# A change to a kernel

A Trainium2 kernel in raw Bass. Each change is traced through the code before it is run; then its result is given, and at the end why.

## The inputs

From the reference program:

~~~python
kernel_name = 'mk_seq_postln_d2_jaxref_r8_4a9e5d'
~~~

The reference program's inputs, by name, type and shape:

~~~text
L0_attn_x: float32 [2, 1024, 128]
L0_attn_Wq: float32 [128, 128]
L0_attn_Wk: float32 [128, 128]
L0_attn_Wv: float32 [128, 128]
L0_ffn_router_w: float32 [128, 8]
L0_ffn_w1: float32 [8, 128, 512]
L0_ffn_b1: float32 [8, 512]
L0_ffn_w2: float32 [8, 512, 128]
L0_ffn_b2: float32 [8, 128]
L1_attn_Wq: float32 [128, 16, 64]
L1_attn_Wkv_down: float32 [128, 32]
L1_attn_Wk_up: float32 [32, 16, 64]
L1_attn_Wv_up: float32 [32, 16, 64]
L1_attn_Wout: float32 [16, 64, 128]
L1_ffn_gate_w: float32 [8, 128]
L1_ffn_gate_b: float32 [8]
L1_ffn_w1: float32 [8, 512, 128]
L1_ffn_b1: float32 [8, 512]
L1_ffn_w2: float32 [8, 128, 512]
L1_ffn_b2: float32 [8, 128]
~~~

## The kernel

This version passes the check below. Parts that the changes do not touch are left out, as marked.

~~~python
from contextlib import ExitStack
import concourse.bass as bass
from concourse import mybir
ALU = mybir.AluOpType
ACT = mybir.ActivationFunctionType
AX = mybir.AxisListType
F32 = mybir.dt.float32
F16 = mybir.dt.float16
BF16 = mybir.dt.bfloat16
I32 = mybir.dt.int32
P = 128
D = 128
EPS = 1e-5
NEG = -1e38
KB = 4
def build(nc, x_tok_d, x_t_d, wq0, wk0, wv0_t, router, w1a_d, b1a_d, w2a_d, b2a_d,
# ... lines 17 to 20 left out
    S = T // B
    NT = T // P
    NS = S // P
    E = router.shape[1]
# ... lines 25 to 27 left out
    H, HD, LD = wq1_t.shape[1], wq1_t.shape[0], wkv.shape[1]
    G = H * LD // P
    HG = H // G
    CAP = max(round(T / E), 4)
    TILES = (E * CAP // P, NT + E - 1)
    SCALE0, SCALE1 = float(D) ** -0.5, float(HD) ** -0.5
    ctx = ExitStack()
    with ctx:
        def sb(name, shape, dt=F32):
            return ctx.enter_context(nc.sbuf_tensor(name, shape, dt))
        def sem(name):
            return ctx.enter_context(nc.semaphore(name))
        x0 = sb("x0", [P, NT, D])
        xt = sb("xt", [P, T])
        pre = sb("pre", [P, NT, D])
        xa_gate = sb("xa_gate", [P, NT, D + 1])
        xa = xa_gate[:, :, 0:D]
        xb = sb("xb", [P, NT, D])
        stats = sb("stats", [P, NT, 6])
# ... lines 47 to 53 stand in the diff
        tile_no = cf[:, 3 * P:3 * P + TILES[1] * E].rearrange("p (t e) -> p t e", e=E)
        more_cols = 3 * P + TILES[1] * E
        half = cf[:, more_cols:more_cols + NT]
# ... lines 57 to 62 stand in the diff
        low_row = cb[:, 5 * P:6 * P]
        ones_f = sb("ones_f", [1, P])
        w1 = sb("w1", [P, E, W1])
        w2 = sb("w2", [P, E, FC, D])
        b2 = sb("b2", [1, E, D])
        rt = sb("rt", [P, 2, E])
        gb = sb("gb", [1, E])
        wsm = sb("wsm", [P, 3, P])
        wkv_s = sb("wkv_s", [P, 4, LD])
        wqk = sb("wqk", [P, H * LD])
        wvo = sb("wvo", [P, G, D])
        psum = ctx.enter_context(nc.psum_tensor("psum", [P, 8, 512], F32))
        rows_d = [nc.dram_tensor("rows0", [T, D + 1], F32, kind="Internal").ap(),
# ... lines 76 to 81 stand in the diff
        s_heads = sem("head_weights_in")
        s_rows = [sem("rows0_stored"), sem("rows1_stored")]
        s_alone = sem("alone_stored")
        def load_experts(eng, layer):
            w1_d, b1_d, w2_d, b2_d = ((w1a_d, b1a_d, w2a_d, b2a_d), (w1b_d, b1b_d, w2b_d, b2b_d))[layer]
            eng.dma_start(w1[:, :, 0:F], w1_d.rearrange("e d f -> d e f")).then_inc(s_w[layer], 16)
            eng.dma_start(w1[:, :, F:W1], b1_d.rearrange("p (e c) -> p e c", c=FC)).then_inc(s_w[layer], 16)
            for e in range(E):
                eng.dma_start(w2[:, e], w2_d[e].rearrange("(c p) d -> p c d", p=P)).then_inc(s_w[layer], 16)
            eng.dma_start(b2[:], b2_d.rearrange("(o e) d -> o e d", o=1)).then_inc(s_w[layer], 16)
        EXPERT_LOADS = 16 * (3 + E)
# ... lines 93 to 101 stand in the diff
                dve.wait_ge(self.bn, t + 1)
                dve.bn_aggr(mv[:, t, :], stats[:, t, :]).then_inc(self.stats, 1)
            def root(self, pool, c):
                ts = slice(c * KB, (c + 1) * KB)
                pool.wait_ge(self.stats, KB * (c + 1))
                pool.tensor_scalar(var[:, ts], mv[:, ts, 1], EPS, None, ALU.add).then_inc(self.var, 1)
                pool.wait_ge(self.var, c + 1)
                pool.tensor_tensor(rstd[:, ts], var[:, ts], half[:, ts], ALU.pow).then_inc(self.rstd, 1)
            def apply(self, dve, c):
                dve.wait_ge(self.rstd, c + 1)
                for t in range(c * KB, (c + 1) * KB):
                    dve.tensor_scalar(self.dst[:, t, :], self.src[:, t, :], mv[:, t, 0:1], rstd[:, t:t + 1],
                                      ALU.subtract, ALU.mult).then_inc(self.done, 1)
# ... lines 115 to 123 left out
        cnt = sb("cnt", [P, NT, E])
        count = sb("count", [P, NT])
        full = sb("full", [P, NT, NT])
        nth = sb("nth", [P, NT])
# ... lines 128 to 134 stand in the diff
        table = sb("table", [P, max(TILES)], I32)
        owner = sb("owner", [1, max(TILES)], I32)
# ... lines 137 to 143 stand in the diff
        xr = sb("xr", [P, 512])
        class Route:
            def __init__(self, layer, norm, bank):
                self.layer, self.norm, self.bank = layer, norm, bank
                self.tiles = TILES[layer]
                (self.tr, self.trc, self.lg, self.ch, self.pick, self.cnt, self.cntd, self.dif, self.ex, self.gate,
                 self.hot, self.sum, self.table) = (sem(f"r{layer}_{n}") for n in (
# ... lines 151 to 153 left out
            def turn(self, pe, c):
                pe.wait_ge(self.norm.done, KB * (c + 1))
                if c >= 1:
                    pe.wait_ge(self.cntd, c)
                for t in range(KB):
                    mm = pe.transpose(psum[:, self.bank, t * P:(t + 1) * P], self.norm.dst[:, c * KB + t, :], ident)
                mm.then_inc(self.tr, 1)
            def copy(self, act, c):
                act.wait_ge(self.tr, c + 1)
                if c >= 1:
                    act.wait_ge(self.lg, c)
                nc.scalar.copy(xr[:], psum[:, self.bank, :]).then_inc(self.trc, 1)
# ... lines 166 to 174 left out
            def step(self, dve, ins):
                self.n += 1
                ins.then_inc(self.ch, 1)
                dve.wait_ge(self.ch, self.n)
            def choose(self, dve, c):
# ... lines 180 to 190 left out
                if self.layer == 0:
                    dve.tensor_tensor(soft[:, ts], lg[:, ts], wide(top[:, ts]), ALU.subtract).then_inc(self.dif, 1)
# ... lines 193 to 196 left out
            def tally(self, pe, c):
                pe.wait_ge(self.pick, c + 1)
                at = 2 * P
# ... lines 200 to 214 left out
            def settle(self, dve, c):
                ts = slice(c * KB, (c + 1) * KB)
                at = 2 * P
# ... lines 218 to 220 left out
                dve.tensor_tensor(cnt[:, ts], psum[:, self.bank, at:at + KB * E].rearrange("p (t e) -> p t e", e=E),
                                  pick[:, ts], ALU.mult).then_inc(self.cntd, 1)
                if self.layer == 0:
                    dve.wait_ge(self.ex, c + 1)
                    self.step(dve, dve.tensor_reduce(den_r[:, ts], soft[:, ts], AX.X, ALU.add))
                    dve.reciprocal(xa_gate[:, ts, D], den_r[:, ts]).then_inc(self.gate, 1)
# ... lines 227 to 245 left out
                self.step(dve, dve.scalar_tensor_tensor(high[:, ts], over[:, ts], float(E * held - 1), high[:, ts],
                                                        ALU.add, ALU.add))
                self.high_rows(dve, ts, KB)
            def high_rows(self, dve, ts, n):
                k = self.tiles
                self.step(dve, dve.tensor_tensor(in_tile[:, ts, 0:k],
                                                 tile_no[:, 0:k, 0].unsqueeze(1).broadcast_to((P, n, k)),
                                                 high[:, ts].unsqueeze(2).broadcast_to((P, n, k)), ALU.is_equal))
                dve.tensor_scalar(hot_high[:, ts, 0:k], in_tile[:, ts, 0:k], code_p, None, ALU.mult)
                dve.tensor_tensor(hot_high[:, ts, k:2 * k], in_tile[:, ts, 0:k],
                                  code_t[:, ts].unsqueeze(2).broadcast_to((P, n, k)), ALU.mult).then_inc(self.hot, n)
            def sum_table(self, pe):
                k = self.tiles
                pe.wait_ge(self.hot, NT * (1 + self.layer))
# ... lines 260 to 263 left out
            def take_table(self, dve):
                k = self.tiles
                dve.wait_ge(self.sum, 1)
                self.step(dve, dve.tensor_scalar(table_f[:, 0:k], psum[:, self.bank, k:2 * k], float(P), float(T),
                                                 ALU.mult, ALU.add))
                dve.tensor_tensor(table[:, 0:k], table_f[:, 0:k], psum[:, self.bank, 0:k], ALU.add
                                  ).then_inc(self.table, 1)
            def settle_all(self, dve):
# ... lines 272 to 291 stand in the diff
                self.step(dve, dve.tensor_copy(owner[:], own_f[:]))
        GROUPS = NT // KB
        def groups_due(i, lag):
            c, r = divmod(i - lag - (KB - 1), KB)
            return [c] if r == 0 and 0 <= c < GROUPS else []
# ... lines 297 to 300 left out
        alone = Norm("alone", xb, src=xa, src_ready=norm0.done)
        norm2 = Norm("n2", xa)
        route1 = Route(1, norm2, 4)
        routes = (route0, route1)
# ... lines 305 to 311 stand in the diff
                    return c2.enter_context(nc.sbuf_tensor(name, shape, dt))
                qk = sb2("qk", [P, P])
                qt = sb2("qt", [P, T])
                v = sb2("v", [P, NT, D])
                prob = sb2("prob", [P, 2, S])
                prob_t = sb2("prob_t", [P, 2, NS, P])
                m = sb2("m", [P, NT])
# ... lines 319 to 325 stand in the diff
                s_sc, s_m, s_nm, s_exp, s_tr, s_trc, s_o, s_oc = (sem("a0_" + n) for n in (
                    "scored", "max", "neg_max", "exp", "turned", "turned_copied", "out", "out_taken"))
# ... lines 328 to 348 stand in the diff
                    sp.dma_start(hw[:, :, P:P + LD], wku_t).then_inc(s_heads, 16)
                    sp.dma_start(hw[:, :, P + LD:P + 2 * LD], wvu_t).then_inc(s_heads, 16)
                    sp.dma_start(hw[:, :, P + 2 * LD:], wout).then_inc(s_heads, 16)
                    load_experts(sp, 0)
                    for c in range(GROUPS):
                        sp.wait_ge(route.gate, c + 1)
# ... lines 355 to 366 stand in the diff
                        for c in groups_due(i, 4):
                            if c < GROUPS - 1:
# ... lines 369 to 375 stand in the diff
                        mm = pe.matmul(psum[:, t // KB, (t % KB) * D:(t % KB + 1) * D], xt[:, t * P:(t + 1) * P],
                                       wsm[:, 2, :], start=True, stop=True)
                        if t % KB == KB - 1:
                            mm.then_inc(s_v, 1)
# ... lines 380 to 382 left out
                                  start=True, stop=True).then_inc(s_qt, 1)
                    def scores(i):
                        b, r = divmod(i, NS)
                        if i == 0:
# ... lines 387 to 392 stand in the diff
                        for c in range(0, w, 512):
                            k = min(512, w - c)
                            last = c + k == w
                            dst = psum[:, 2 * (i % 2) + c // 512, 0:k]
# ... lines 397 to 399 left out
                    def turn(i):
                        r = i % NS
                        pe.wait_ge(s_exp, i + 1)
# ... lines 403 to 410 left out
                    def weigh(i):
                        b, r = divmod(i, NS)
                        pe.wait_ge(s_trc, first[i + 1])
                        if i >= 1:
                            pe.wait_ge(norm.pre, i)
                        for j in range(r + 1):
# ... lines 417 to 434 stand in the diff
                            scores(i + 1)
                        if 1 <= i <= NT:
                            weigh(i - 1)
                        if i < NT:
                            turn(i)
                        for c in groups_due(i, 3):
                            route.turn(pe, c)
                        for c in groups_due(i, 4):
# ... lines 443 to 453 stand in the diff
                                       psum[:, c, :].rearrange("p (t d) -> p t d", d=D)).then_inc(s_vc, 1)
                    def exponentials(i):
                        w = (i % NS + 1) * P
# ... lines 457 to 459 left out
                        nc.scalar.activation(prob[:, i % 2, 0:w],
                                             psum[:, 2 * (i % 2):2 * (i % 2) + 2, :].rearrange("p a n -> p (a n)")[:, 0:w],
                                             ACT.Exp, bias=nm[:, i:i + 1], scale=SCALE0,
                                             accum_out=den[:, i:i + 1]).then_inc(s_exp, 1)
                    def copy_turned(i):
                        r = i % NS
                        for c in range(r // KB + 1):
# ... lines 467 to 471 left out
                            nc.scalar.copy(prob_t[:, i % 2, c * KB:c * KB + k, :],
# ... lines 473 to 475 left out
                    for i in range(TURNS):
                        if i < NT:
                            copy_turned(i)
                        if i + 1 < NT:
                            exponentials(i + 1)
                        for c in groups_due(i, 3):
# ... lines 482 to 494 stand in the diff
                        dve.wait_ge(s_qt, c + 1)
                        dve.tensor_copy(qt[:, c * 512:(c + 1) * 512], psum[:, 4 + c, :]).then_inc(s_qtc, 1)
                    def row_max(i):
                        w = (i % NS + 1) * P
                        dve.wait_ge(s_sc, i + 1)
                        dve.tensor_reduce(m[:, i:i + 1], psum[:, 2 * (i % 2):2 * (i % 2) + 2, :].rearrange(
                            "p a n -> p (a n)")[:, 0:w], AX.X, ALU.max).then_inc(s_m, 1)
                        dve.wait_ge(s_m, i + 1)
                        dve.tensor_scalar(nm[:, i:i + 1], m[:, i:i + 1], -SCALE0, None, ALU.mult).then_inc(s_nm, 1)
                    def take(i):
                        dve.wait_ge(s_exp, i + 1)
# ... lines 506 to 508 left out
                        dve.scalar_tensor_tensor(pre[:, i, :], psum[:, 6, 0:D], rden[:, i:i + 1],
                                                 x0[:, i, :], ALU.mult, ALU.add).then_inc(norm.pre, 1)
                        norm.take(dve, i)
                    row_max(0)
                    for i in range(TURNS):
                        if i + 1 < NT:
# ... lines 515 to 534 stand in the diff
            W = (D + 1, D)[layer]
            c3 = ExitStack()
            with c3, nc.Block() as block:
                def sb3(name, shape, dt=F32):
                    return c3.enter_context(nc.sbuf_tensor(f"f{layer}_{name}", shape, dt))
                def sm(name):
                    return sem(f"f{layer}_{name}")
# ... lines 542 to 546 left out
                summed = sb3("summed", [P, UN, D])
                normed = sb3("normed", [P, UN, D])
                bn = sb3("bn", [P, UN, 6])
# ... lines 550 to 553 left out
                idx_out = sb3("idx_out", [P, UN], I32)
                s_in = [sm(f"rows_in{w}") for w in range(UN)]
                s_out = [sm(f"scattered{w}") for w in range(UN)]
                (s_clear, s_ix, s_keep, s_tr, s_trc, s_w1, s_h, s_ra, s_rb, s_y, s_pre, s_bn, s_st, s_var, s_root, s_norm) = (
# ... lines 558 to 563 stand in the diff
                    return not isinstance(t, int) or t >= n
                def nth_of(t, k, off):
                    return t // UN if k is None else k + off // UN
                def expert_of(eng, t, k, off):
                    if layer == 0:
                        return t * P // CAP if k is None else (UN * P // CAP) * k + (off * P) // CAP
                    at = owner[0:1, t:t + 1] if k is None else owner[0:1, bass.ds(UN * k + off, 1)]
                    return eng.value_load(at, min_val=0, max_val=E - 1)
                def over_tiles(eng, body):
                    stop = UN * ((tiles - 4) // UN)
# ... lines 574 to 578 left out
                    for t in range(stop, tiles):
                        body(t, None, t)
                @block.gpsimd
                def _(pool):
                    last_token = pool.to_reg(T - 1)
                    def gather(w):
                        pool.indirect_dma_start(
                            rows[:, w, :], None, rows_d[layer], bass.IndirectOffsetOnAxis(ap=idx_in[:, w:w + 1], axis=0),
# ... lines 587 to 593 left out
                    pool.wait_ge(s_rows[layer], 16 * GROUPS)
# ... lines 595 to 597 left out
                    if layer == 0:
                        alone.root(pool, GROUPS - 1)
                        pool.wait_ge(s_alone, 16 * GROUPS)
# ... lines 601 to 604 left out
                    def step(t, k, off):
                        w = off % UN
                        if later(t, 1):
                            if there(t + UN):
                                pool.wait_ge(s_ix, t + UN + 1)
                                pool.wait_ge(s_keep, t + 1)
                            if later(t, 2):
                                pool.wait_ge(s_norm, t - 1)
                            take_root(t - 1, (w - 1) % UN)
                        else:
                            pool.wait_ge(s_ix, UN + 1)
                            pool.wait_ge(s_keep, 1)
                        if there(t + UN):
                            gather(w)
                        if later(t, 2):
                            scatter((w - 2) % UN)
                    over_tiles(pool, step)
                    pool.wait_ge(s_norm, tiles - 1)
                    take_root(tiles - 1, (tiles - 1) % UN)
                    scatter((tiles - 2) % UN)
                    pool.wait_ge(s_norm, tiles)
                    scatter((tiles - 1) % UN)
                    for w in range(UN):
                        pool.wait_ge(s_out[w], 16 * len(range(w, tiles, UN)))
                if layer == 0:
                    @block.sync
                    def _(sp):
# ... lines 632 to 637 stand in the diff
                        if later(t, 2):
                            pe.wait_ge(s_trc, t - 1)
                        pe.transpose(psum[:, off % 2, 0:P], rows[:, off % UN, 0:D], ident).then_inc(s_tr, 1)
                    def hidden(t, k, off):
# ... lines 642 to 644 left out
                        if later(t, 2):
                            pe.wait_ge(s_ra, t - 1)
                            pe.wait_ge(s_rb, t - 1)
# ... lines 648 to 652 left out
                    def out(t, k, off):
# ... lines 654 to 656 left out
                        pe.wait_ge(s_rb, t + 1)
                        if later(t, 2):
                            pe.wait_ge(s_pre, t - 1)
                        dst_y = psum[:, 6 + par, 0:D]
# ... lines 661 to 668 left out
                    def step(t, k, off):
                        if there(t + 1):
                            hidden(t + 1, k, off + 1)
                        if there(t + 2):
# ... lines 673 to 678 stand in the diff
                        act.wait_ge(s_tr, t + 1)
                        if later(t, 2):
                            act.wait_ge(s_h, t - 1)
                        nc.scalar.copy(rows_t[:, off % 2, :], psum[:, off % 2, 0:P]).then_inc(s_trc, 1)
                        if later(t, UN):
                            act.wait_ge(s_pre, t - UN + 1)
                        nc.scalar.copy(keep[:, off % UN, :], rows[:, off % UN, :]).then_inc(s_keep, 1)
                    def choose(t, k, off):
                        e = expert_of(act, t, k, off)
                        nc.scalar.copy(w1_now[:, off % UN:off % UN + 1, :], w1[:, bass.ds(e, 1), :]).then_inc(s_w1, 1)
                    def relu(t, k, off):
                        par = off % 2
                        if later(t, 2):
                            act.wait_ge(s_ra, t - 1)
                            act.wait_ge(s_rb, t - 1)
# ... lines 694 to 701 left out
                    act.wait_ge(s_w[layer], EXPERT_LOADS)
# ... lines 703 to 708 left out
                    def step(t, k, off):
                        if there(t + 1):
                            relu(t + 1, k, off + 1)
                        if there(t + 2):
                            copy_rows(t + 2, k, off + 2)
# ... lines 714 to 719 stand in the diff
                        par = off % 2
                        dve.wait_ge(s_h, t + 1)
                        if later(t, 2):
                            dve.wait_ge(s_y, t - 1)
                        for c in (1, 3):
                            ins = dve.tensor_scalar(hid[:, par, c, :],
                                                    psum[:, 3 + 2 * par, (c // 2) * P:(c // 2 + 1) * P],
                                                    w1_now[:, off % UN, F + c:F + c + 1], 0.0, ALU.add, ALU.max)
                        ins.then_inc(s_rb, 1)
                    def column(k, off):
                        return table[:, off:off + 1] if k is None else table[:, bass.ds(UN * k + off, 1)]
                    def index_in(t, k, off):
                        if later(t, UN):
                            dve.wait_ge(s_tr, t - UN + 1)
                        dve.tensor_scalar(idx_in[:, off % UN:off % UN + 1], column(k, off), 1.0, None, ALU.mult
                                          ).then_inc(s_ix, 1)
                    def add_up(t, k, off):
                        w = off % UN
                        y = psum[:, 6 + off % 2, 0:D]
# ... lines 739 to 742 left out
                        if layer == 0:
                            dve.scalar_tensor_tensor(summed[:, w, :], y, keep[:, w, D:D + 1], keep[:, w, 0:D],
                                                     ALU.mult, ALU.add).then_inc(s_pre, 1)
                        else:
                            dve.tensor_tensor(summed[:, w, :], y, keep[:, w, :], ALU.add).then_inc(s_pre, 1)
                        dve.wait_ge(s_pre, t + 1)
                        dve.bn_stats(bn[:, w, :], summed[:, w, :]).then_inc(s_bn, 1)
                        dve.wait_ge(s_bn, t + 1)
                        dve.tensor_scalar(idx_out[:, w:w + 1], column(k, off), 1.0, None, ALU.mult)
                        dve.bn_aggr(mean[:, w, :], bn[:, w, :]).then_inc(s_st, 1)
                        dve.wait_ge(s_st, t + 1)
                        dve.tensor_scalar(var_e[:, w:w + 1], mean[:, w, 1:2], EPS, None, ALU.add).then_inc(s_var, 1)
                    def apply(t, k, off):
                        w = off % UN
                        dve.wait_ge(s_root, t + 1)
                        dve.tensor_scalar(normed[:, w, :], summed[:, w, :], mean[:, w, 0:1], root[:, w:w + 1],
                                          ALU.subtract, ALU.mult).then_inc(s_norm, 1)
                    dve.wait_ge(route.table, 1)
# ... lines 761 to 768 left out
                    def step(t, k, off):
                        if there(t + UN):
                            index_in(t + UN, k, off + UN)
                        if there(t + 1):
                            relu(t + 1, k, off + 1)
                        if later(t, 1):
                            apply(t - 1, k, off - 1)
                        add_up(t, k, off)
                    over_tiles(dve, step)
                    apply(tiles - 1, None, tiles - 1)
        def attend1(src, dst):
            c2 = ExitStack()
            with c2:
                def sb2(name, shape, dt=F32):
                    return c2.enter_context(nc.sbuf_tensor("a1_" + name, shape, dt))
                def sm(name):
                    return sem("a1_" + name)
# ... lines 786 to 789 left out
                with ExitStack() as c3, nc.Block() as block:
# ... lines 791 to 799 left out
                    def _(pool):
                        pool.memset(latv[:, :, 2 * LD:2 * LD + 2], 1.0).then_inc(s_one, 1)
                    @block.tensor
                    def _(pe):
# ... lines 804 to 829 left out
                    def _(act):
                        for c in range(GROUPS):
                            cols = slice(c * GC, (c + 1) * GC)
                            act.wait_ge(s_tr, c + 1)
                            nc.scalar.copy(xt[:, cols], psum[:, c % 2, :]).then_inc(s_trc, 1)
                            for j in range(NJ):
# ... lines 836 to 840 left out
                                nc.scalar.copy(hi, psum[:, 2 + n % 4, :]).then_inc(s_ph, 1)
                            act.wait_ge(s_v, c + 1)
                            hi, ps = by_token(c)
                            nc.scalar.copy(hi[:, :, 0:LD], ps).then_inc(s_vh, 1)
                    @block.vector
                    def _(dve):
                        def split(c):
                            cols = slice(c * GC, (c + 1) * GC)
                            for j in range(NJ):
                                n = NJ * c + j
                                dve.wait_ge(s_ph, n + 1)
                                if j == 0:
                                    for r in (1, 3):
                                        rs = slice(r * LD, (r + 1) * LD)
                                        ins = dve.tensor_tensor(lat[rs, cols], psum[rs, 2 + n % 4, :], lat[rs, cols],
                                                                ALU.subtract)
                                else:
                                    if c >= 2 and j == 1:
                                        dve.wait_ge(s_st[c % 2], 32 * (c // 2))
                                    ins = dve.tensor_tensor(ql[:, c % 2, j - 1, :], psum[:, 2 + n % 4, :],
# ... lines 861 to 864 left out
                            dve.tensor_tensor(hi[:, :, LD:2 * LD], ps, hi[:, :, 0:LD], ALU.subtract).then_inc(s_vl, 1)
# ... lines 866 to 868 left out
                    def _(sp):
                        for c in range(GROUPS):
                            sp.dma_start(src[:, c * KB:(c + 1) * KB, :], by_group(x2_d, c)).then_inc(s_got[c], 16)
                        load_experts(sp, 1)
                        for c in range(GROUPS):
                            sp.wait_ge(s_pl, NJ * (c + 1))
# ... lines 875 to 877 left out
                        for s in s_st:
                            sp.wait_ge(s, 16 * GROUPS)
                with ExitStack() as c3, nc.Block() as block:
# ... lines 881 to 918 left out
                    def _(sp):
                        def load(u, w, h):
                            if not early(u, UN):
                                sp.wait_ge(s_sc, NG * (u - UN + 1))
                            b = w % B
                            for r in range(4):
                                sp.dma_start(q[r * LD:(r + 1) * LD, w, :],
                                             q_d[r // 2][bass.ds(h * LD, LD), b * S:(b + 1) * S]).then_inc(s_q[w], 16)
                        over_units(sp, load)
                    @block.tensor
                    def _(pe):
                        def max_piece(u, w, turns, n):
# ... lines 931 to 936 left out
                            done = c + wd == (i + 1) * P
# ... lines 938 to 943 left out
                        def score(u, w, g, bank):
# ... lines 945 to 949 left out
                            at = 0
                            for j in groups[g]:
                                lo = j * P
                                while lo < S:
                                    k = min(S - lo, 512 - at % 512)
                                    if at // 512 != bank:
                                        lo, at = lo + k, at + k
# ... lines 957 to 966 left out
                                    lo, at = lo + k, at + k
# ... lines 968 to 1025 left out
                    def _(act):
# ... lines 1027 to 1052 left out
                    def _(dve):
                        def maximum(u, w, n):
# ... lines 1055 to 1058 left out
                            dve.tensor_reduce(nmax[:, w, i + NS * (c // 512):i + NS * (c // 512) + 1],
                                              psum[:, n % 2, 0:wd], AX.X, ALU.max, negate=True).then_inc(s_mt, 1)
# ... lines 1061 to 1065 left out
                        def diagonal(u, w, i):
# ... lines 1067 to 1070 left out
                            dve.tensor_scalar(diag[:, w, i, :], ident_b, nmax[:, w, i:i + 1], None,
                                              ALU.mult).then_inc(s_dg, 1)
# ... lines 1073 to 1079 left out
                        def output_recip(u, b):
                            dve.reciprocal(rden[:], sums[:, b, :, 2 * LD]).then_inc(s_rd, 1)
                        def output_scaled(u, b, h):
                            dve.wait_ge(s_wh, u + 1)
                            dve.wait_ge(s_rd, u + 1)
                            dve.tensor_tensor(y_all[:, b * NS:(b + 1) * NS, bass.ds(h * LD, LD)], whole[:],
                                              rden[:].unsqueeze(2).broadcast_to((P, NS, LD)), ALU.mult).then_inc(s_y, 1)
# ... lines 1087 to 1112 left out
                    def _(pool):
# ... lines 1114 to 1118 left out
                with ExitStack() as c3, nc.Block() as block:
                    yt = c3.enter_context(nc.sbuf_tensor("a1_yt", [P, 2, G, P], F32))
                    s_tr, s_trc, s_o = (sm("o_" + n) for n in ("turned", "copied", "out"))
                    norm, route = norm2, route1
                    TURNS = NT + 9
                    @block.tensor
                    def _(pe):
# ... lines 1126 to 1132 left out
                        for t in range(TURNS):
                            if t + 1 < NT:
                                turn(t + 1)
                            if t < NT:
                                pe.wait_ge(s_trc, t + 1)
                                if t >= 2:
                                    pe.wait_ge(norm.pre, t - 1)
# ... lines 1140 to 1145 left out
                            for c in groups_due(t, 4):
                                route.logits(pe, c)
                            for c in groups_due(t, 5):
                                route.tally(pe, c)
                        route.sum_table(pe)
                    @block.sync
                    def _(sp):
                        for c in range(GROUPS):
                            sp.wait_ge(norm.done, KB * (c + 1))
                            sp.dma_start(by_group(rows_d[1], c), dst[:, c * KB:(c + 1) * KB, :]).then_inc(s_rows[1], 16)
                    @block.scalar
                    def _(act):
                        for t in range(TURNS):
                            if t < NT:
# ... lines 1160 to 1162 left out
                                nc.scalar.copy(yt[:, t % 2], psum[:, t % 2, :].rearrange("p (g q) -> p g q", q=P)
                                               ).then_inc(s_trc, 1)
                            for c in groups_due(t, 3):
                                route.copy(act, c)
                    @block.vector
                    def _(dve):
                        for t in range(TURNS):
                            if t < NT:
                                dve.wait_ge(s_o, t + 1)
                                dve.tensor_tensor(pre[:, t, :], psum[:, 2 + t % 2, 0:D], src[:, t, :], ALU.add
# ... lines 1173 to 1197 stand in the diff
    f[:, 3 * P:3 * P + tiles * E] = np.repeat(np.arange(tiles), E)
    at = 3 * P + tiles * E
    f[:, at:at + NT] = -0.5
# ... lines 1201 to 1206 stand in the diff
                        np.where(i[:, None] > i[None, :], NEG, 0.0),
                        np.tile(i - (P - 1), (P, 1))], axis=1).astype(np.float32)
    return f, b
def kernel(**inputs):
    import numpy as np
    import concourse.bacc as bacc
    from concourse.bass_utils import run_bass_kernel_spmd
    a = {k: np.asarray(v) for k, v in inputs.items()}
    x = a["L0_attn_x"]
    B, S, Dm = x.shape
    E = a["L0_ffn_router_w"].shape[1]
    rows = x.reshape(B * S, Dm)
    def bias_columns(b1):
        e, f = b1.shape
        return b1.reshape(e, f // P, P).transpose(2, 0, 1).reshape(P, -1)
    const_f, const_b = constants(B * S, E, B * S // P + E - 1)
    arrays = {
        "x_tok": rows, "x_t": rows.T,
        "wq0": a["L0_attn_Wq"], "wk0": a["L0_attn_Wk"], "wv0_t": a["L0_attn_Wv"].T,
        "router": a["L0_ffn_router_w"],
# ... lines 1227 to 1230 left out
        "gate_w_t": a["L1_ffn_gate_w"].T, "gate_b": a["L1_ffn_gate_b"],
# ... lines 1232 to 1242 left out
~~~

## The check

Each version is built for the chip and then run in the instruction-level simulator with its race detector on. The run must end, and the outputs must be finite and agree with the reference within bounds. A version can fail by a data race, a semaphore race, a deadlock, NaN or inf, wrong values, a read of memory that it has not written, or a refusal by the build. The simulator fills memory that was never written with NaN and refuses most reads of bytes that still belong to an earlier tile.

## Change 1, to the kernel above

~~~diff
--- before.py
+++ after.py
@@ -47,7 +47,7 @@
         mv = sb("mv", [P, NT, 2])
         var = sb("var", [P, NT])
         rstd = sb("rstd", [P, NT])
-        cf = sb("cf", [P, 4 * P + NT * E + E * NT + 32])
+        cf = sb("cf", [P, 4 * P + NT * E + E * NT + E * E])
         ident = cf[:, 0:P]
         rank = cf[:, P:P + NT * E].rearrange("p (t e) -> p t e", e=E)
         edge = cf[:, 2 * P:2 * P + E * NT].rearrange("p (e j) -> p e j", j=NT)
@@ -57,6 +57,8 @@
         code_t = cf[:, more_cols + NT:more_cols + 2 * NT]
         code_p = cf[:, more_cols + 2 * NT:more_cols + 2 * NT + 1]
         eps = cf[:, more_cols + 2 * NT + 1:more_cols + 2 * NT + 2]
+        earlier_at = more_cols + 2 * NT + 2
+        earlier = cf[:, earlier_at:earlier_at + E * E].rearrange("p (e f) -> p e f", f=E)
         cb = sb("cb", [P, 6 * P], BF16)
         ident_b, ones_b, upper_b = (cb[:, i * P:(i + 1) * P] for i in range(3))
         mask_qk, mask_kq = (cb[:, i * P:(i + 1) * P] for i in range(3, 5))
@@ -76,6 +78,7 @@
                   nc.dram_tensor("rows1", [T, D], F32, kind="Internal").ap()]
         x2_d = nc.dram_tensor("x2", [T, D], F32, kind="Internal").ap()
         q_d = nc.dram_tensor("q_parts", [2, H * LD, T], F16, kind="Internal").ap()
+        s_first = sem("first_weights_in")
         s_small = sem("small_weights_in")
         s_x = sem("x_in")
         s_w = [sem("experts0_in"), sem("experts1_in")]
@@ -93,9 +96,9 @@
         class Norm:
             def __init__(self, name, dst, src=None, src_ready=None):
                 self.dst, self.src = dst, pre if src is None else src
-                self.pre, self.bn, self.stats, self.var, self.rstd, self.done = (sem(f"{name}_{n}") for n in (
-                    "pre", "bn", "stats", "var", "rstd", "normed"))
-                self.pre = src_ready or self.pre
+                self.bn, self.stats, self.var, self.rstd, self.done = (sem(f"{name}_{n}") for n in (
+                    "bn", "stats", "var", "rstd", "normed"))
+                self.pre = src_ready or sem(f"{name}_pre")
             def take(self, dve, t):
                 dve.wait_ge(self.pre, t + 1)
                 dve.bn_stats(stats[:, t, :], self.src[:, t, :]).then_inc(self.bn, 1)
@@ -128,7 +131,7 @@
         low = sb("low", [P, NT])
         over = sb("over", [P, NT])
         high = sb("high", [P, NT])
-        in_tile = sb("in_tile", [P, NT, max(TILES)])
+        in_tile = sb("in_tile", [P, NT, max(TILES)], BF16)
         hot_low = sb("hot_low", [P, NT, P], BF16)
         hot_high = sb("hot_high", [P, NT, 2 * max(TILES)], BF16)
         table_f = sb("table_f", [P, max(TILES)])
@@ -137,7 +140,8 @@
         tot = sb("tot", [P, E])
         more = sb("more", [P, E, NT])
         used = sb("used", [P, E])
-        ends = sb("ends", [P, 2, E])
+        before = sb("before", [P, E, E])
+        ends = sb("ends", [P, E])
         offs = sb("offs", [P, E])
         past = sb("past", [1, max(TILES), E])
         own_f = sb("own_f", [1, max(TILES)])
@@ -272,20 +276,15 @@
                 tiles = TILES[1]
                 self.step(dve, dve.tensor_tensor(more[:], tot[:].unsqueeze(2).broadcast_to((P, E, NT)), edge, ALU.is_gt))
                 self.step(dve, dve.tensor_reduce(used[:], more[:], AX.X, ALU.add))
-                self.step(dve, dve.tensor_copy(ends[:, 0, :], used[:]))
-                k, at = 1, 0
-                while k < E:
-                    self.step(dve, dve.tensor_copy(ends[:, 1 - at, 0:k], ends[:, at, 0:k]))
-                    self.step(dve, dve.tensor_tensor(ends[:, 1 - at, k:E], ends[:, at, k:E], ends[:, at, 0:E - k],
-                                                     ALU.add))
-                    k, at = 2 * k, 1 - at
-                self.step(dve, dve.tensor_tensor(offs[:], ends[:, at, :], used[:], ALU.subtract))
-                self.step(dve, dve.tensor_scalar(offs[:], offs[:], -1.0, None, ALU.add))
+                self.step(dve, dve.tensor_tensor(before[:], used[:].unsqueeze(1).broadcast_to((P, E, E)), earlier, ALU.mult))
+                self.step(dve, dve.tensor_reduce(offs[:], before[:], AX.X, ALU.add))
                 self.step(dve, dve.tensor_tensor(cnt[:], pick[:], offs[:].unsqueeze(1).broadcast_to((P, NT, E)), ALU.mult))
                 self.step(dve, dve.tensor_reduce(high[:], cnt[:], AX.X, ALU.add))
-                self.step(dve, dve.tensor_tensor(high[:], high[:], nth[:], ALU.add))
+                self.step(dve, dve.scalar_tensor_tensor(high[:], high[:], -1.0, nth[:], ALU.add, ALU.add))
                 self.high_rows(dve, slice(0, NT), NT)
-                self.step(dve, dve.tensor_tensor(past[:], ends[0:1, at, :].unsqueeze(1).broadcast_to((1, tiles, E)),
+                self.take_table(dve)
+                self.step(dve, dve.tensor_tensor(ends[:], offs[:], used[:], ALU.add))
+                self.step(dve, dve.tensor_tensor(past[:], ends[0:1, :].unsqueeze(1).broadcast_to((1, tiles, E)),
                                                  tile_no[0:1, 0:tiles, :], ALU.is_le))
                 self.step(dve, dve.tensor_reduce(own_f[:], past[:], AX.X, ALU.add))
                 self.step(dve, dve.tensor_scalar(own_f[:], own_f[:], float(E - 1), None, ALU.min))
@@ -305,7 +304,7 @@
         def store_alone(eng, c):
             eng.wait_ge(alone.done, KB * (c + 1))
             eng.dma_start(by_group(x2_d, c), xb[:, c * KB:(c + 1) * KB, :]).then_inc(s_alone, 16)
-        def attend0():
+        def attend0(hw):
             c2 = ExitStack()
             with c2, nc.Block() as block:
                 def sb2(name, shape, dt=F32):
@@ -319,7 +318,6 @@
                 nm = sb2("nm", [P, NT])
                 den = sb2("den", [P, NT])
                 rden = sb2("rden", [P, NT])
-                hw = sb2("hw", [HD, H, P + 2 * LD + D])
                 cb_f = sb2("cb_f", [P, 6 * P])
                 s_qk, s_qkc, s_qt, s_qtc, s_v, s_vc = (sem("a0_" + n) for n in
                                                        ("qk", "qk_copied", "q", "q_copied", "v", "v_copied"))
@@ -328,21 +326,14 @@
                 s_rd = sem("a0_recip")
                 norm, route = norm0, route0
                 TURNS = NT + 9
-                s_hw, s_hwc, s_ones, s_cb_in, s_cb = (sem("a0_" + n) for n in (
-                    "head_w", "head_w_copied", "ones", "masks_in", "masks"))
+                s_ones, s_cb_in, s_cb = (sem("a0_" + n) for n in ("ones", "masks_in", "masks"))
                 first = [sum((r % NS) // KB + 1 for r in range(i)) for i in range(NT + 1)]
                 @block.sync
                 def _(sp):
-                    sp.dma_start(wsm[:, 0, :], wq0).then_inc(s_small, 16)
-                    sp.dma_start(wsm[:, 1, :], wk0).then_inc(s_small, 16)
+                    sp.dma_start(wsm[:, 0, :], wq0).then_inc(s_first, 16)
+                    sp.dma_start(wsm[:, 1, :], wk0).then_inc(s_first, 16)
                     sp.dma_start(xt[:], x_t_d).then_inc(s_x, 16)
-                    sp.dma_start(wsm[:, 2, :], wv0_t).then_inc(s_small, 16)
-                    sp.dma_start(cb_f[:], const_b_d).then_inc(s_cb_in, 16)
-                    sp.dma_start(cf[:], const_f_d).then_inc(s_small, 16)
                     sp.dma_start(x0[:], x_tok_d.rearrange("(t p) d -> p t d", p=P)).then_inc(s_x, 16)
-                    sp.dma_start(rt[:, 0, :], router).then_inc(s_small, 16)
-                    sp.dma_start(rt[:, 1, :], gate_w_t).then_inc(s_small, 16)
-                    sp.dma_start(gb[:], gate_b.rearrange("(o e) -> o e", o=1)).then_inc(s_small, 16)
                     for r in range(4):
                         sp.dma_start(wkv_s[:, r, :], wkv).then_inc(s_small, 16)
                     sp.dma_start(hw[:, :, 0:P], wq1_t).then_inc(s_heads, 16)
@@ -355,12 +346,10 @@
                         sp.dma_start(by_group(rows_d[0], c), xa_gate[:, c * KB:(c + 1) * KB, :]).then_inc(s_rows[0], 16)
                         if c >= 1:
                             store_alone(sp, c - 1)
-                    sp.wait_ge(s_heads, 64)
                 @block.gpsimd
                 def _(pool):
                     pool.memset(ones_f[:], 1.0).then_inc(s_ones, 1)
-                    pool.wait_ge(s_cb_in, 16)
-                    pool.tensor_copy(cb[:], cb_f[:]).then_inc(s_cb, 1)
+                    pool.wait_ge(s_small, 16 * 8)
                     for i in range(TURNS):
                         for c in groups_due(i, 1):
                             norm.root(pool, c)
@@ -369,7 +358,7 @@
                                 alone.root(pool, c)
                 @block.tensor
                 def _(pe):
-                    pe.wait_ge(s_small, 16 * 11)
+                    pe.wait_ge(s_first, 48)
                     pe.matmul(psum[:, 7, 0:P], wsm[:, 0, :], wsm[:, 1, :], start=True, stop=True).then_inc(s_qk, 1)
                     pe.wait_ge(s_x, 32)
                     for t in range(NT):
@@ -387,6 +376,7 @@
                             pe.wait_ge(s_qtc, T // 512)
                             pe.wait_ge(s_vc, T // 512)
                             pe.wait_ge(s_cb, 1)
+                            pe.wait_ge(s_small, 16 * 8)
                         if i >= 2:
                             pe.wait_ge(s_exp, i - 1)
                         w = (r + 1) * P
@@ -417,18 +407,6 @@
                             mm = pe.matmul(psum[:, 6, 0:D], prob_t[:, i % 2, j, :], v[:, b * NS + j, :],
                                            start=(j == 0), stop=(j == r))
                         mm.then_inc(s_o, 1)
-                    def head_weights():
-                        pe.wait_ge(s_heads, 64)
-                        pe.wait_ge(s_exp, NT)
-                        for h in range(H):
-                            mm = pe.matmul(psum[:, 0, h * LD:(h + 1) * LD], hw[:, h, 0:P], hw[:, h, P:P + LD],
-                                           start=True, stop=True)
-                        mm.then_inc(s_hw, 1)
-                        for h in range(H):
-                            o = (h % HG) * LD
-                            mm = pe.matmul(psum[o:o + LD, 1, (h // HG) * D:(h // HG + 1) * D],
-                                           hw[:, h, P + LD:P + 2 * LD], hw[:, h, P + 2 * LD:], start=True, stop=True)
-                        mm.then_inc(s_hw, 1)
                     scores(0)
                     for i in range(TURNS):
                         if i + 1 < NT:
@@ -443,11 +421,17 @@
                             route.logits(pe, c)
                         for c in groups_due(i, 5):
                             route.tally(pe, c)
-                        if i == NT + 1:
-                            head_weights()
                     route.sum_table(pe)
                 @block.scalar
                 def _(act):
+                    act.dma_start(wsm[:, 2, :], wv0_t).then_inc(s_first, 16)
+                    act.dma_start(cb_f[:], const_b_d).then_inc(s_cb_in, 16)
+                    act.dma_start(cf[:], const_f_d).then_inc(s_small, 16)
+                    act.dma_start(rt[:, 0, :], router).then_inc(s_small, 16)
+                    act.dma_start(rt[:, 1, :], gate_w_t).then_inc(s_small, 16)
+                    act.dma_start(gb[:], gate_b.rearrange("(o e) -> o e", o=1)).then_inc(s_small, 16)
+                    act.wait_ge(s_cb_in, 16)
+                    nc.scalar.copy(cb[:], cb_f[:]).then_inc(s_cb, 1)
                     for c in range(T // 512):
                         act.wait_ge(s_v, c + 1)
                         nc.scalar.copy(v[:, c * KB:(c + 1) * KB, :],
@@ -482,13 +466,9 @@
                             route.copy(act, c)
                         for c in groups_due(i, 4):
                             route.exp(act, c)
-                        if i == NT + 1:
-                            act.wait_ge(s_hw, 1)
-                            nc.scalar.copy(wqk[:], psum[:, 0, :]).then_inc(s_hwc, 1)
-                            act.wait_ge(s_hw, 2)
-                            nc.scalar.copy(wvo[:], psum[:, 1, :].rearrange("p (g d) -> p g d", d=D)).then_inc(s_hwc, 1)
                 @block.vector
                 def _(dve):
+                    dve.wait_ge(s_small, 16 * 8)
                     dve.wait_ge(s_qk, 1)
                     dve.tensor_copy(qk[:], psum[:, 7, 0:P]).then_inc(s_qkc, 1)
                     for c in range(T // 512):
@@ -515,20 +495,24 @@
                             row_max(i + 1)
                         if 1 <= i <= NT:
                             take(i - 1)
+                        for c in groups_due(i, 5):
+                            if c < GROUPS - 1:
+                                alone.apply(dve, c)
                         for c in groups_due(i, 2):
-                            norm.apply(dve, c)
+                            if c < GROUPS - 1:
+                                norm.apply(dve, c)
+                        if i == NT:
+                            norm.apply(dve, GROUPS - 1)
                         for c in groups_due(i, 4):
                             route.choose(dve, c)
                         for c in groups_due(i, 5):
                             route.settle(dve, c)
-                            if c < GROUPS - 1:
-                                alone.apply(dve, c)
                         for c in groups_due(i, 3):
                             if c < GROUPS - 1:
                                 for t in range(c * KB, (c + 1) * KB):
                                     alone.take(dve, t)
                     route.take_table(dve)
-        def experts(layer, dst_d):
+        def experts(layer, dst_d, hw=None):
             tiles = TILES[layer]
             route = routes[layer]
             UN = 4
@@ -558,6 +542,8 @@
                     sm(n) for n in (
                         "rows_cleared", "index_in", "row_kept", "row_turned", "row_copied", "w1_chosen", "hidden", "relu_act",
                         "relu_dve", "out", "summed", "bn", "stats", "var", "root", "normed"))
+                if layer == 0:
+                    s_hw = sm("head_weights")
                 def there(t):
                     return not isinstance(t, int) or t < tiles
                 def later(t, n):
@@ -632,6 +618,22 @@
                         store_alone(sp, GROUPS - 1)
                 @block.tensor
                 def _(pe):
+                    def head_queries():
+                        pe.wait_ge(s_heads, 64)
+                        for h in range(H):
+                            at = P * 2 + (h % (H // 2)) * LD
+                            mm = pe.matmul(psum[:, 2 + h // (H // 2), at:at + LD], hw[:, h, 0:P], hw[:, h, P:P + LD],
+                                           start=True, stop=True)
+                        mm.then_inc(s_hw, 1)
+                    def head_outputs():
+                        for h in range(H):
+                            o, g = (h % HG) * LD, h // HG
+                            at = P * 2 + (g % 2) * D
+                            mm = pe.matmul(psum[o:o + LD, 4 + g // 2, at:at + D],
+                                           hw[:, h, P + LD:P + 2 * LD], hw[:, h, P + 2 * LD:], start=True, stop=True)
+                        mm.then_inc(s_hw, 1)
+                    if layer == 0:
+                        head_queries()
                     pe.wait_ge(s_w[layer], EXPERT_LOADS)
                     def turn(t, k, off):
                         pe.wait_ge(s_in[off % UN], 16 * (nth_of(t, k, off) + 1))
@@ -673,6 +675,8 @@
                             turn(t + 2, k, off + 2)
                         out(t, k, off)
                     over_tiles(pe, step)
+                    if layer == 0:
+                        head_outputs()
                 @block.scalar
                 def _(act):
                     def copy_rows(t, k, off):
@@ -714,6 +718,11 @@
                         if there(t + 3):
                             choose(t + 3, k, off + 3)
                     over_tiles(act, step)
+                    if layer == 0:
+                        act.wait_ge(s_hw, 1)
+                        nc.scalar.copy(wqk[:].rearrange("p (a n) -> p a n", a=2), psum[:, 2:4, 2 * P:4 * P])
+                        act.wait_ge(s_hw, 2)
+                        nc.scalar.copy(wvo[:].rearrange("p (a g) d -> p a (g d)", a=2), psum[:, 4:6, 2 * P:4 * P])
                 @block.vector
                 def _(dve):
                     def relu(t, k, off):
@@ -1173,25 +1182,28 @@
                                                   ).then_inc(norm.pre, 1)
                                 norm.take(dve, t)
                             for c in groups_due(t, 1):
-                                norm.apply(dve, c)
+                                if c < GROUPS - 1:
+                                    norm.apply(dve, c)
+                            if t == NT - 1:
+                                norm.apply(dve, GROUPS - 1)
                             for c in groups_due(t, 4):
                                 route.choose(dve, c)
                             for c in groups_due(t, 5):
                                 route.settle(dve, c)
                         route.settle_all(dve)
-                        route.take_table(dve)
                     @block.gpsimd
                     def _(pool):
                         for c in range(GROUPS):
                             norm.root(pool, c)
-        attend0()
-        experts(0, x2_d)
+        with nc.sbuf_tensor("hw", [HD, H, P + 2 * LD + D], F32) as hw:
+            attend0(hw)
+            experts(0, x2_d, hw)
         attend1(xb, xa)
         experts(1, out_d)
 def constants(T, E, tiles):
     import numpy as np
     NT = T // P
-    f = np.zeros((P, 4 * P + NT * E + E * NT + 32), np.float32)
+    f = np.zeros((P, 4 * P + NT * E + E * NT + E * E), np.float32)
     f[:, 0:P] = np.eye(P)
     f[:, P:P + NT * E] = np.tile(E - np.arange(E), NT)
     f[:, 2 * P:2 * P + E * NT] = np.tile(P * np.arange(NT), E)
@@ -1201,6 +1213,7 @@
     f[:, at + NT:at + 2 * NT] = np.arange(NT) - NT
     f[:, at + 2 * NT] = np.arange(P)
     f[:, at + 2 * NT + 1] = EPS
+    f[:, at + 2 * NT + 2:at + 2 * NT + 2 + E * E] = np.tril(np.ones((E, E)), -1).reshape(-1)
     i = np.arange(P)
     b = np.concatenate([np.eye(P), np.ones((P, P)), (i[:, None] <= i[None, :]),
                         np.where(i[None, :] > i[:, None], NEG, 0.0),
~~~

### Trace

1. Hunks in order:
 - `cf` grows to `4 * P + NT * E + E * NT + E * E`, and `earlier` is a view of it.
 - A new semaphore `s_first`. `Norm` makes its `pre` semaphore only when there is no `src_ready`.
 - `in_tile` becomes BF16. `before` is new, and `ends` loses a dimension.
 - `settle_all` replaces the doubling scan and now calls `take_table`.
 - `hw` moves to an outer scope. Loads are split between SP and ACT, and ACT rather than GpSimd makes `cb`.
 - `s_small` waits become 16 * 8, and PE waits for `s_first` 48.
 - The head-weight products move to `experts(0)`, PSUM banks 2 to 5, columns 256 to 511, with `s_hw`.
 - DVE order changes for `norm.apply` and `alone.apply`. `constants` fills the new block.

2. Sizes. `wqk` [P, H * LD] took a 512-column bank, so H * LD is 512. `lat` uses four row blocks of LD over 128 partitions, so LD = 32, H = 16, G = 4, HG = 4. With v in banks 0 up and qt in banks 4 up, T/512 is at most 4. Take T = 2048, NT = 16, E = 8 as an example consistent with the code. `earlier_at` is then 384 + 184 + 32 + 2 = 602, and 64 more ends at 666. `cf` has 512 + 128 + 128 + 64 = 832. It fits, and `constants` uses the same offset and width.

3. Does `earlier` give the same offsets? `np.tril(..., -1)` has entry (e, f) = 1 for f < e. `before[e, f]` is `used[f]` times that, and the X reduction gives the exclusive sum. The old `offs` was inclusive minus `used` minus 1; the missing -1 now sits in `scalar_tensor_tensor(high, high, -1.0, nth, ALU.add, ALU.add)`. With one-hot `pick` the result is equal. `ends = offs + used` is the inclusive sum. Each op goes through `self.step`, which waits for its completion. The arithmetic closes.

4. Can `take_table` inside `settle_all` block? It waits for `self.sum`, which PE raises after `hot` reaches NT * 2. `high_rows(dve, slice(0, NT), NT)` adds its NT just before. The other NT comes from the low part, in unprinted lines unchanged by the diff. The later `owner` chain depends on nothing else, and its last step waits. No cycle.

5. `in_tile` in BF16 holds 0 or 1 exactly. Its products go to `hot_high`, already BF16, with small integers. `code_p` remains a single fp32 pointer scalar. Exact and legal.

6. Load counts. `s_first` gets wq0 and wk0 from SP and wv0 from ACT: 48. `s_small` gets cf, rt twice and gb from ACT (64) and four `wkv_s` loads from SP (64): 128 = 16 * 8. Every wait asks for the full total, so the Trainium skill's warning about partial counts of DMAs sharing a semaphore does not bite. Who reads `cf` early? PE reads `ident` only after `scores(0)`, which has the new wait; DVE and GpSimd start with the wait. `cb` is written by ACT after `s_cb_in` 16, and PE waits for `s_cb`. ACT blocks only on its own DMA before copying v, so no cycle forms.

7. `Norm`: `alone` still gets `norm0.done`; others get a new semaphore. Equivalent.

8. DVE order in `attend0`. For c = 3 the old turn was i = 17; now `if i == NT` applies it at 16, after `take(15)`. GpSimd runs `norm.root(3)` at its turn 16, after `alone.root(2)` at turn 15, whose stats DVE issued at turn 14. `alone.apply(2)` at turn 16 comes before `norm.apply(3)` and needs only that root. For c < 3 the shared `mv` rows of group c are read by `norm.apply` at 5 + 4c, rewritten by `alone.take` at 6 + 4c after `done`, and used by `alone.apply` at 8 + 4c; the `rstd` rows are rewritten by GpSimd's `alone.root` at 7 + 4c. Group slices are disjoint. In `attend1`, `t == NT - 1` follows `take(15)` in the same trip, and GpSimd's root loop has no other wait. Closed.

9. `hw` lifetime. It is allocated around `attend0(hw)` and `experts(0, x2_d, hw)`. The dropped `sp.wait_ge(s_heads, 64)` guarded the end of its old scope; now PE waits `s_heads` 64 (four loads of 16) in `head_queries`, before the scope ends. Space: 16 * 320 * 4 = 20,480 bytes, previously also live beside `qt`, `v`, `prob` and `prob_t`. The experts scope replaces those by UN- or 2-deep buffers; several of its lines are left out, so no total can be formed.

10. `head_queries`, in numbers: h = 0 to bank 2 columns 256:288, h = 7 to 480:512, h = 8 to bank 3 at 256, h = 15 to 480:512. ACT's `psum[:, 2:4, 2 * P:4 * P]` split as (a n) puts h at h * 32 of `wqk`. `head_outputs`: g = 0, 1 in bank 4 at 256 and 384, g = 2, 3 in bank 5. `wvo` as (a g) d matches. Output partitions `o` are 0, 32, 64, 96, a legal column tile.

11. Do the expert matmuls destroy the query products? The DVE `relu` reads bank 3 + 2 * par, columns 0:256, so hidden values use the lower half. Later `first_mm` matmuls clear written-bits over the bank, but by the Trainium skill's PSUM page not the data. The kernel already reads v from a bank filled by four separate start=True matmuls. Nothing accumulates in the upper half.

12. `head_outputs` overwrites the upper half of banks 4 and 5 after all `out`s. `out(15)` waits `s_rb` 16, so DVE has left bank 5. ACT's matching wait is in left-out lines 654 to 656, but ACT's own queue already orders its reads before its copy, and PE multiplying ACT's relu output requires it.

13. Can ACT's first copy collide with DVE? After `relu(15)` ACT waits only for `s_hw` 1, met long before. `s_h` 16 shows that hidden(14) and hidden(15) have been written, so PE is finished with banks 2 and 3. DVE's `relu(14)` reads bank 3 columns 0:256. ACT's printed waits for tile 15 reach `s_rb` 14, meaning tiles 0 to 13; lines 694 to 701 are left out. PE may issue hidden(15) after `out(13)`, while DVE is still in `add_up(12)`, before `relu(14)`. So the printed waits do not exclude two reads of bank 3 at one time. The Trainium skill's PSUM page counts reads against reads as a collision on the chip. The bytes are disjoint and both are reads, so no value depends on order; a failure needs an overlap in time and a checker that counts two reads.

14. The second ACT copy waits `s_hw` 2, after `out(15)`, hence after DVE `relu(15)`. It is clean. Neither copy increments a semaphore; `wqk` and `wvo` are used in the next layer, past the end of this block.

15. Weighing: counts, arithmetic, lifetimes and order close. The riskiest new access is ACT's `psum[:, 2:4, 2 * P:4 * P]` against DVE's `relu(14)`; against PE it is closed by `s_hw` 1 and `s_h`, while against DVE only a read-read overlap on some timings remains. A pass is the likelier result, with a bank conflict as the main alternative.

Verdict before the run: it passes the check (chance of passing: 69 in 100).

### Result

The version failed with a data race.

~~~text
PsumBankConflict: PSUM bank conflict (core 0): Activation READ(psum) and the earlier DVE READ(psum) both use PSUM bank 3, partitions 0-31, and nothing orders them: the earlier instruction is DVE instruction #390 and engine Activation is only synchronized with DVE instructions through #382.
Prior Instruction I-2082 : DVE TensorScalarPtr out=[dt.float32@f0_hid_set+384:[[1024, 128], [1, 128]]] in=[dt.float32@psum_set+1664:[[4096, 128], [1, 128]], dt.float32@f0_w1_now_set+1547:[[2064, 128], [1, 1]], 0] op0=AluOpType.add reverse0=False op1=AluOpType.max reverse1=False apply_transpose=False is_tensor_scalar_addr=False is_scalar_tensor_tensor=False is_tensor_tensor_scan=False negate_second_output=False  update:S[f0_relu_dve]++1
Current Instruction I-1826 : ACT TensorCopy wait:S[f0_head_weights]>=1 out=[dt.float32@wqk_set:[[512, 128], [1, 512]]] in=[dt.float32@psum_set+1280:[[4096, 128], [512, 2], [1, 256]]] 
~~~

## Trying a fix

Step 13 found it. The current instruction, I-1826, is ACT's `wqk` copy after `f0_head_weights` reaches 1. The prior one, I-2082, is DVE #390, the c = 3 half of `relu(14)` in bank 3; ACT is synchronized only through #382. It needs a wait on `s_rb`.

~~~diff
--- before.py
+++ after.py
@@ -721,4 +721,5 @@
                     if layer == 0:
                         act.wait_ge(s_hw, 1)
+                        act.wait_ge(s_rb, tiles)
                         nc.scalar.copy(wqk[:].rearrange("p (a n) -> p a n", a=2), psum[:, 2:4, 2 * P:4 * P])
                         act.wait_ge(s_hw, 2)
~~~

Each DVE `relu` raises `s_rb` once, so the count `tiles` puts every DVE read of banks 3 and 5 before both ACT copies. DVE's last `relu` needs PE, GpSimd and earlier ACT work, none of it behind these copies, so no cycle is likely. No space is added. What remains is a second fault in the tail of `experts(0)` or the changed second layer, such as the two ACT copies without an increment at the end of their block. Chance of passing: 85 in 100.

The patched version passed the check.

The run confirms that ordering ACT after DVE's `relu` reads cures the fault; nothing was run on a chip. With `tiles` even, `tiles - 1` would do for the first copy. The patch also waits for `relu(tiles - 1)` in bank 5, so it gives up that overlap. `relu(14)` rests on the trace's example of 16 tiles. The two ACT copies without an increment drew no complaint. No other printed place needs mending.

## Why change 1 failed

The deciding rule is in the message and on the Trainium skill's PSUM page: two engines may not access one bank and quadrant at once, reads included, even at disjoint columns. By that page a chip whose reads overlap reports `PSUM_COLLISION` and mostly returns wrong data. Whether these two overlap in time on a chip is not run. Before the change the copy was made in `attend0` from bank 0, after `pe.wait_ge(s_exp, NT)` and PE's own write there, with no DVE `relu` beside it.

The trace in hindsight. Step 13 found the exact pair, then discounted it: "no value depends on order; a failure needs an overlap in time and a checker that counts two reads". That does not hold by the page the step itself cites, where colliding readers mostly get wrong data. The check counts the conflict as a data race, and its message rests on the fact that "nothing orders them", not on an observed overlap.

Step 15 repeated the error by calling this "only a read-read overlap on some timings" and forecasting a pass. The printed waits already gave no order for this pair, and the message confirms that the left-out lines 694 to 701 give none either. The tile numbers 14 and 15 came from an assumed count of 16; for an even count the argument holds as `tiles - 2` and `tiles - 1`. Step 14's ordering of the second copy stands, since `out` waits `pe.wait_ge(s_rb, t + 1)`, and the patched version passed.

To carry over. When a new access uses the spare part of a PSUM bank that another engine still reads or writes in the same 32-partition quadrant, check that a wait, or a chain of waits, orders it against that engine's accesses there. Disjoint columns, and both sides being reads, do not remove the need for it.
